# A change to a kernel

A Trainium2 kernel in raw Bass. Each change is traced through the code before it is run; then its result is given, and at the end why.

## The inputs

From the reference program:

~~~python
kernel_name = 'mk_conv_preact_d4_conv_nchw128_r2_8325ff'
~~~

The reference program's inputs, by name, type and shape:

~~~text
x: float32 [4, 64, 48, 48]
L0_conv_dw_w: float32 [64, 1, 3, 3]
L0_conv_dw_b: float32 [64]
L0_conv_ln_g: float32 [64]
L0_conv_ln_b: float32 [64]
L0_conv_w_off: float32 [64, 72]
L0_conv_b_off: float32 [72]
L0_conv_w_mask: float32 [64, 36]
L0_conv_b_mask: float32 [36]
L0_conv_w_in: float32 [64, 64]
L0_conv_b_in: float32 [64]
L0_conv_w_out: float32 [64, 64]
L0_conv_b_out: float32 [64]
L0_conv_bn_g: float32 [64]
L0_conv_bn_b: float32 [64]
L0_conv_bn_mean: float32 [64]
L0_conv_bn_var: float32 [64]
L1_conv_off_w0: float32 [18, 64, 3, 3]
L1_conv_off_b0: float32 [18]
L1_conv_dw0: float32 [64, 64, 3, 3]
L1_conv_db0: float32 [64]
L1_conv_off_w1: float32 [18, 64, 3, 3]
L1_conv_off_b1: float32 [18]
L1_conv_dw1: float32 [64, 64, 3, 3]
L1_conv_db1: float32 [64]
L1_conv_wg_w1: float32 [8, 128]
L1_conv_wg_b1: float32 [8]
L1_conv_wg_w2: float32 [2, 8]
L1_conv_wg_b2: float32 [2]
L1_conv_gp_w1: float32 [32, 64]
L1_conv_gp_b1: float32 [32]
L1_conv_gp_w2: float32 [32, 32]
L1_conv_gp_b2: float32 [32]
L1_conv_gp_w3: float32 [64, 32]
L1_conv_gp_b3: float32 [64]
L1_conv_cr_w: float32 [64, 64]
L1_conv_cr_b: float32 [64]
L2_conv_w1: float32 [32, 64]
L2_conv_b1: float32 [32]
L2_conv_a1: float32 []
L2_conv_w2: float32 [32, 64]
L2_conv_b2: float32 [32]
L2_conv_a2: float32 []
L2_conv_wa: float32 [64, 64]
L2_conv_ba: float32 [64]
L2_conv_aa: float32 []
L3_conv_W1: float32 [32, 64]
L3_conv_b1: float32 [32]
L3_conv_W2: float32 [36864, 32]
L3_conv_b2: float32 [36864]
~~~

## The kernel

This version passes the check below. Parts that the changes do not touch are left out, as marked.

~~~python
import concourse.bass as bass
from concourse import mybir
from contextlib import ExitStack, contextmanager
F32 = mybir.dt.float32
U32 = mybir.dt.uint32
ALU = mybir.AluOpType
ACT = mybir.ActivationFunctionType
AX = mybir.AxisListType
NB, C, HH, WW = 4, 64, 48, 48
PIX = HH * WW
COLS = 2 * PIX
PT = 128
TPI = PIX // PT
# ... lines 14 to 17 left out
IH, IW = 4, 6
WH, WX = IH + 6, IW + 6
# ... lines 20 to 23 left out
CH = ROWS * WW
CPI = HH // ROWS
TPC = CH // PT
# ... lines 27 to 31 left out
HID = 32
# ... lines 33 to 43 left out
        before, self.off, self.n = self.n, self.n + i * per, 0
# ... lines 45 to 55 left out
def load_stage(nc, k):
# ... lines 57 to 81 left out
    for h in range(2):
        r = slice(64 * h, 64 * h + 64)
# ... lines 84 to 92 left out
    with nc.Block() as block:
# ... lines 94 to 102 left out
        def _(pool):
# ... lines 104 to 107 left out
            pool.memset(k["ones"][:, :], 1.0).then_inc(cleared, 1)
            pool.wait_ge(cleared, 1)
    return loads
def vector_setup(nc, k):
    ctx = k["ctx"]
    steps = signal(k, "setup_steps")
    rooted = signal(k, "bn_rooted")
    with nc.Block() as block:
# ... lines 116 to 120 left out
        def _(v):
            step = Chain(v, steps)
# ... lines 123 to 129 left out
            step(v.reciprocal(bn[:, 1:2], bn[:, 0:1]))
# ... lines 131 to 134 left out
def group_norm(nc, k, tag, padded, loads=()):
    ctx = k["ctx"]
    x, xn, xp, st = k["x"], k["xn"], k["xp"], k["stats"]
    ps = k["psum"]
    sums = signal(k, tag + "_sums")
# ... lines 140 to 145 left out
    steps = signal(k, tag + "_steps")
    loaded = signal(k, tag + "_loaded")
    x3 = x[:, :].rearrange("p (b n) -> p b n", b=2)
    with nc.Block() as block:
        @block.vector
        def _(v):
            step = Chain(v, steps)
            v.tensor_reduce(st[:, 0:2], x3, AX.X, ALU.add).then_inc(sums, 1)
# ... lines 154 to 157 left out
            step(v.reciprocal(st[:, 10:12], st[:, 8:10]))
# ... lines 159 to 162 left out
        def _(pe):
            pe.wait_ge(sums, 1)
# ... lines 165 to 168 left out
        def _(act):
# ... lines 170 to 175 left out
            if padded:
                for b in range(2):
                    act.wait_ge(normed, b + 1)
                    act.activation(xp[:, b, 1:HH + 1, 1:WW + 1],
                                   xn[:, PIX * b:PIX * b + PIX].rearrange("p (y x) -> p y x", y=HH), ACT.Copy)
# ... lines 181 to 189 left out
def offsets0(nc, k, om):
    ctx, ps, xp, xn = k["ctx"], k["psum"], k["xp"], k["xn"]
# ... lines 192 to 194 left out
    S = {n: signal(k, "off0_" + n) for n in
         ("conv_ps", "conv", "mean_ps", "cent", "sq", "var_ps", "root", "z", "gelu", "om_ps", "om",
          "proj_ps", "proj", "steps", "cleared")}
# ... lines 198 to 205 left out
    with nc.Block() as block:
        @block.tensor
        def _(pe):
# ... lines 209 to 214 left out
            def chunk(b2, r, after):
# ... lines 216 to 229 left out
                for t in range(TPC):
                    mm = pe.matmul(p_om[:, t, 0:2 * OM], gel[:, PT * t:PT * t + PT], k["wom"][:, :],
# ... lines 232 to 260 left out
        def _(v):
            step = Chain(v, S["steps"])
            for b2 in range(2):
                with v.Fori(0, CPI) as r, step.body(r, 1, CPI):
# ... lines 265 to 268 left out
                    step(v.reciprocal(inv, root))
# ... lines 270 to 279 left out
def window_counts(nc, k, om):
    ctx, ps, st = k["ctx"], k["psum"], k["small"]
    S = {n: signal(k, "wide_" + n) for n in ("top", "turned", "steps", "flag")}
    with nc.Block() as block:
        @block.vector
        def _(v):
            step = Chain(v, S["steps"])
# ... lines 287 to 296 left out
def window_weights(nc, k, om, hp, hn, A, parts, rest, tmp):
    ctx = k["ctx"]
    S = {n: signal(k, "ww_" + n) for n in
         ("shifted", "exped", "steps", "hats", "ready", "prod", "used", "a", "part", "cleared")}
# ... lines 301 to 315 left out
    POOLED = (1, 4, 7)
    with nc.Block() as block:
        @block.scalar
        def _(act):
# ... lines 320 to 323 left out
            for q in range(3):
                for u in range(W):
                    act.wait_ge(S["a"], 1 + (W * (q - 1) + u + 1 if q else 0))
                    act.activation(parts[:, :, u, q, :, :], by_row((A, rest, A)[q], u), ACT.Copy)\
# ... lines 328 to 339 left out
        def _(v):
            step = Chain(v, S["steps"])
# ... lines 342 to 348 left out
            step(v.reciprocal(top, top))
# ... lines 350 to 355 left out
            own = [q for q in range(9) if q not in POOLED]
            for n in range(9):
                q = own[n - (n + 1) // 3] if n % 3 != 2 else POOLED[n // 3]
# ... lines 359 to 370 left out
                elif n % 3 == 2:
# ... lines 372 to 381 left out
def window_taps(nc, k, parts, att, pr, tail):
    ps, xq, x = k["psum"], k["xproj"], k["x"]
    BF = mybir.dt.bfloat16
    S = {n: signal(k, "wt_" + n) for n in
         ("turned", "at", "spread", "prod", "sum1", "sum2", "acc", "gated", "gate", "added")}
# ... lines 387 to 402 left out
    with nc.Block() as block:
        @block.gpsimd
        def _(pool):
            def chunk(b2, r, n, first, last):
# ... lines 407 to 414 left out
        def _(act):
            def keep(n, u):
                act.wait_ge(S["turned"], n * W + (u + 1))
                act.activation(att[0:R, CH * u:CH * u + CH], p_t[u % 2], ACT.Copy).then_inc(S["at"], 1)
            def gate(n):
                act.wait_ge(S["acc"], n * W + 2 * W)
                act.wait_ge(S["added"], n + 1)
# ... lines 422 to 424 left out
            def chunk(b2, r, n, first, last):
                for u in range(W):
# ... lines 427 to 429 left out
                    if u == 1 and not first:
# ... lines 431 to 436 left out
        def _(pe):
            def turn(n, u):
                pe.wait_ge(S["at"], n * W + (u if u else 1))
                for t in range(TPC):
                    mm = pe.transpose(p_t[u % 2][:, PT * t:PT * t + PT],
                                      flat[:, bass.ds(n * (TPC * W * R) + (t * W * R + u * R), R)], k["identb"][:, :])
                mm.then_inc(S["turned"], 1)
            def gather_sums(n, u):
# ... lines 445 to 449 left out
                pe.matmul(p_y, k["wout"][:, :], prod[u][4], start=False, stop=(u == W - 1)).then_inc(S["acc"], 1)
            def chunk(b2, r, n, first, last):
                for u in range(W):
# ... lines 453 to 461 left out
                    elif not first:
                        gather_sums(n - 1, u + 3)
            pe.sem_inc(S["added"], 1)
# ... lines 465 to 473 left out
        def _(v_):
            def finish(n):
# ... lines 476 to 479 left out
                v_.tensor_tensor(xs, xs, yb[0], ALU.add).then_inc(S["added"], 1)
            def chunk(b2, r, n, first, last):
                for u in range(W):
                    v_.wait_ge(S["acc"], n * W + (u + 1))
# ... lines 484 to 489 left out
                    if u == 2 and not first:
                        finish(n - 1)
            v_.sem_inc(S["acc"], W)
            walk(v_, chunk)
            finish(2 * CPI - 1)
def pixels_out(nc, k, tag, window, buf, loads=()):
    ps = k["psum"]
# ... lines 497 to 501 left out
    S = {n: signal(k, tag + "_" + n) for n in ("xs", "turned", "pp", "stored0", "stored1", "loaded", "xs0")}
# ... lines 503 to 507 left out
    with nc.Block() as block:
# ... lines 509 to 532 left out
        def _(act):
            for b2, r, n, par in turns(act):
                act.wait_ge(S["turned"], n + 2)
                act.wait_ge(S[f"stored{par}"], (n + (1 - par)) * 16)
                act.activation(pp[par], p_x[par], ACT.Copy).then_inc(S["pp"], 1)
# ... lines 538 to 554 left out
def quads(nc, k, tag, groups):
    ctx = k["ctx"]
    A = k["arena"]
# ... lines 558 to 571 left out
    with nc.Block() as block:
# ... lines 573 to 581 left out
        def _(act):
            for bb in range(2):
# ... lines 584 to 586 left out
                copy(act, lambda o, i: act.activation(o, i, ACT.Copy), 1).then_inc(spread, 1)
# ... lines 588 to 612 left out
def places(nc, k, tag, om, base, goff, idx, frac, ns, xfirst, tmp, mask):
    ctx = k["ctx"]
    steps = signal(k, tag + "_steps")
# ... lines 616 to 620 left out
    with nc.Block() as block:
        @block.vector
        def _(v):
            step = Chain(v, steps)
            if mask is not None:
# ... lines 626 to 633 left out
                step(v.reciprocal(top, top))
# ... lines 635 to 653 left out
            for b2 in range(2):
                for h in range(2):
# ... lines 656 to 658 left out
                    v.scalar_tensor_tensor(dst, src, float(G if mask is not None else 1), gb, ALU.mult, ALU.add)
            v.memset(idx[:, M:M + 2, :], 0)
        if mask is not None:
# ... lines 662 to 666 left out
def sample(nc, k, tag, idx, frac, mask, ns, xfirst, row, first):
    ctx, ps = k["ctx"], k["psum"]
    A = k["arena"]
    gat = [A[:, ns * row * i:ns * row * (i + 1)].rearrange("p (s n) -> p s n", s=ns) for i in range(2)]
    at = 2 * ns * row
    w4 = A[:, at:at + 2 * ns * 4].rearrange("p (h s q) -> p h s q", h=2, q=4)
    at += 8 * ns
    S = {n: signal(k, f"{tag}_{n}") for n in
         ("idx0", "idx1", "got0", "got1", "turn", "summed0", "summed1", "turned", "turned_sb",
          "taken", "prod", "act", "add", "steps", "steps_act")}
    stage = k["istage"]
    table = k["tab"].rearrange("r (i n) -> (r i) n", n=row)
    sumw = 128 if first else ns * C
    n_sum = 1 if first else 2
    acc = A[:, at:at + n_sum * sumw].rearrange("p (u n) -> p u n", u=n_sum)
    at += n_sum * sumw
    turned = A[:, at:at + (128 if first else TAPS * 128)]
    at += 128 if first else TAPS * 128
# ... lines 685 to 687 left out
    with nc.Block() as block:
# ... lines 689 to 701 left out
        def _(v):
            step = Chain(v, S["steps"])
# ... lines 704 to 707 left out
            with v.Fori(0, NT) as i, step.body(i, per, NT):
                f4 = frac[:, bass.ds(i * 2, 2), :].rearrange("p t (s a) -> p t s a", a=2)
                wy, wx = (f4[:, :, :, 1], f4[:, :, :, 0]) if xfirst else (f4[:, :, :, 0], f4[:, :, :, 1])
                m = mask[:, bass.ds(i * 2, 2), :] if first else k["ones"][:, 0:1].unsqueeze(2).to_broadcast([128, 2, ns])
# ... lines 712 to 718 left out
                for h in range(2):
# ... lines 720 to 722 left out
                    n = row // 4
# ... lines 724 to 726 left out
                    if first:
                        if h == 0:
                            v.wait_ge(S["taken"], i + 1)
                        v.tensor_reduce(
                            acc[:, 0, 64 * h:64 * h + 64].rearrange("p (g n) -> p g n", g=G),
                            gat[h].rearrange("p (g s) (q n) -> p g n (s q)", g=G, n=n), AX.X, ALU.add)\
                            .then_inc(S[f"summed{h}"], 1)
                    else:
                        v.wait_ge(S["taken"], i * 2 + h + 1)
                        v.tensor_reduce(acc[:, h, :].rearrange("p (s n) -> p s n", n=C),
                                        gat[h].rearrange("p s (q n) -> p s n q", n=n), AX.X, ALU.add)\
                            .then_inc(S[f"summed{h}"], 1)
                if first:
                    v.wait_ge(S["act"], i + 1)
                    xs = k["x"][:, bass.ds(i * PT, PT)]
                    v.tensor_tensor(yb[:, 0:128], yb[:, 0:128], yb[:, 128:256], ALU.mult).then_inc(S["prod"], 1)
                    v.wait_ge(S["prod"], i + 1)
                    v.tensor_tensor(xs, xs, yb[:, 0:128], ALU.add).then_inc(S["add"], 1)
        if first:
            @block.tensor
            def _(pe):
                pe.sem_inc(S["taken"], 1)
                with pe.Fori(0, NT) as i:
                    pe.wait_ge(S["summed0"], i + 2)
                    pe.wait_ge(S["summed1"], i + 2)
                    pe.transpose(ps[:, 0:128], acc[:, 0, :], k["ident"][:, :]).then_inc(S["taken"], 1)
# ... lines 753 to 756 left out
            def _(act):
                act.sem_inc(S["add"], 1)
                with act.Fori(0, NT) as i:
                    act.wait_ge(S["taken"], i + 2)
                    act.activation(turned, ps[:, 0:128], ACT.Copy).then_inc(S["turned_sb"], 1)
# ... lines 762 to 767 left out
        else:
            sc = k["sc"]
            @block.tensor
            def _(pe):
                pe.sem_inc(S["taken"], 2)
                with pe.Fori(0, NT) as i:
                    for h in range(2):
                        n = i * 2 + h + 1
                        pe.wait_ge(S[f"summed{h}"], i + 2)
                        for m in range(TAPS):
                            mm = pe.transpose(ps[:, 128 * m:128 * m + 128], acc[:, h, 128 * m:128 * m + 128],
# ... lines 779 to 786 left out
            def _(act):
                with act.Fori(0, NT) as i:
                    for h in range(2):
                        n = i * 2 + h + 1
                        act.wait_ge(S["taken"], n + 2)
                        act.activation(turned, ps[:, 0:TAPS * 128], ACT.Copy).then_inc(S["turned_sb"], 1)
                        act.wait_ge(S["prod"], n)
                        act.activation(sc[:, h, bass.ds(i * PT, PT)], ps[:, 2048:2176], ACT.Identity,
# ... lines 795 to 798 left out
def offsets1(nc, k, raw, o3, w):
    ps, xp = k["psum"], k["xp"]
    NP = CPI // 2
# ... lines 802 to 804 left out
    S = {n: signal(k, "off1_" + n) for n in ("conv_ps", "raw", "rep_ps", "y", "hi", "dropped", "o3", "ones")}
    p_c = [[ps[:, 512 * (2 * par + h):512 * (2 * par + h) + CH] for h in range(2)] for par in range(2)]
    p_y = [[ps[0:R3, 512 * (4 + 2 * h + c):512 * (4 + 2 * h + c) + CH] for c in range(2)] for h in range(2)]
    raws = raw.rearrange("p (h b i n) -> p h b i n", h=2, b=2, i=NP)
    pairs = [(b2, i, b2 * NP + i) for b2 in range(2) for i in range(NP)]
    four = [(h, c) for h in range(2) for c in range(2)]
    with nc.Block() as block:
        @block.gpsimd
        def _(pool):
            pool.memset(o3, 1.0).then_inc(S["ones"], 1)
            pool.wait_ge(S["ones"], 1)
            for b2, i, n in pairs:
                for e, (h, c) in enumerate(four):
                    pool.wait_ge(S["dropped"], 8 * n + 4 + e + 1)
                    r = 2 * i + c
                    cols = slice((2 * h + b2) * PIX + r * CH, (2 * h + b2) * PIX + r * CH + CH)
# ... lines 821 to 847 left out
        def _(act):
# ... lines 849 to 853 left out
            for b2, i, n in pairs:
                if n == 0:
                    keep(b2, i, n)
                for q in range(2):
                    for e, (h, c) in enumerate(four):
# ... lines 859 to 862 left out
                        act.activation(hi[h][c], y[h][c], ACT.Copy).then_inc(S["hi"], 1)
# ... lines 864 to 878 left out
def widest1(nc, k, raw):
    ps, st, n = k["psum"], k["small"], 128
    S = {n_: signal(k, "wide1_" + n_) for n_ in ("top", "turned", "steps", "flag")}
    with nc.Block() as block:
        @block.vector
        def _(v):
            step = Chain(v, S["steps"])
# ... lines 886 to 893 left out
def turn_offsets1(nc, k, raw, om, w):
    ps, d = k["psum"], k["dram"]
    NO = 2 * NO1
    NP = CPI // 2
    xs = w[:, 0:2 * CH].rearrange("p (h n) -> p h n", h=2)
    raws = raw.rearrange("p (h b m) -> p h b m", h=2, b=2)
    S = {n: signal(k, "to1_" + n) for n in ("xs", "turned", "om", "cleared", "loaded")}
    def turns(eng):
        for b2 in range(2):
            with eng.Fori(0, NP) as i:
                yield b2, i, b2 * NP + i + 1
    with nc.Block() as block:
        @block.scalar
        def _(act):
            act.sem_inc(S["turned"], 2)
            for b2, i, n in turns(act):
                act.wait_ge(S["turned"], n * 2)
                act.activation(xs, raws[:, :, b2, bass.ds(i * CH, CH)], ACT.Copy).then_inc(S["xs"], 1)
        @block.tensor
        def _(pe):
            pe.sem_inc(S["om"], 1)
            for n in range(1, 2 * NP + 1):
                pe.wait_ge(S["xs"], n)
                for c in range(2):
                    pe.wait_ge(S["om"], (n - 1) * 2 + (c + 1))
                    own = slice(64 * c, 64 * c + NO1)
                    for t in range(TPC):
                        for h in range(2):
                            mm = pe.transpose(ps[:, NO * t + NO1 * h:NO * t + NO1 * h + NO1],
                                              xs[own, h, PT * t:PT * t + PT], k["ident"][own, own])
# ... lines 924 to 944 left out
def windows1(nc, k, o3, bmat, win, sc, smp, tmp):
    ps = k["psum"]
    S = {n: signal(k, "win_" + n) for n in
         ("loaded0", "loaded1", "spread", "abs", "hat_x", "z", "b", "pe_turn", "pool_turn", "clamped_v", "sampled", "kept", "conv", "sc")}
# ... lines 949 to 965 left out
    POOLED = [(0, 3), (3, 6), (6, 9), (9, 12), (12, 14), (14, 16), (16, 17)]
    assert FIRST + PAIRS + TAPS == S1
    with nc.Block() as block:
# ... lines 969 to 982 left out
        def _(pe):
            def gen(pe, n, par, mul):
                for s in range(S1):
# ... lines 986 to 991 left out
                    if mul is not None:
                        mul(s)
            def mul(pe, n, par, part):
# ... lines 995 to 1012 left out
                elif part >= PAIRS:
# ... lines 1014 to 1030 left out
        def _(act):
            def gen(act, n, par, mul):
                for s in range(S1):
# ... lines 1034 to 1037 left out
                    if mul is not None:
                        mul(s)
            def mul(act, n, par, part):
                part -= FIRST
                if 0 <= part < PAIRS:
# ... lines 1043 to 1046 left out
                    act.activation(S4[:, :, IH * band:IH * band + IH, 2 * IW * pair:2 * IW * pair + 2 * IW],
                                   pq[part % 2].rearrange("p (s y x) -> p s y x", s=TAPS, y=IH), ACT.Copy)\
# ... lines 1049 to 1053 left out
        def _(v_):
            def gen(v_, n, par, mul):
                for s in range(S1):
# ... lines 1057 to 1066 left out
                    if s == S1 - 1:
                        v_.wait_ge(S["z"], c + 2)
                        own = bmat[par][:, CH * s:CH * s + CH]
                        v_.tensor_scalar(own, own, 0.0, None, ALU.max).then_inc(S["clamped_v"], 1)
                    if mul is not None:
# ... lines 1072 to 1093 left out
def fuse1(nc, k):
    ctx, ps = k["ctx"], k["psum"]
    sc, xn, x, st = k["sc"], k["xn"], k["x"], k["small"]
    S = {n: signal(k, "fuse_" + n) for n in
         ("v", "pe", "act", "steps", "mix_ps", "mixed", "gated", "added", "gsteps")}
# ... lines 1099 to 1111 left out
    with nc.Block() as block:
        @block.vector
        def _(v):
            step = Chain(v, S["steps"])
# ... lines 1116 to 1126 left out
            step(v.reciprocal(st[0:4, 15:16], st[0:4, 14:15]))
# ... lines 1128 to 1138 left out
            v.sem_inc(S["added"], 2)
            for b2, r, n, par in turns(v):
                v.wait_ge(S["mix_ps"], n)
                xs = x[:, bass.ds(r * CH + b2 * PIX, CH)]
                v.tensor_tensor(xs, xs, p_mix[par], ALU.add).then_inc(S["added"], 1)
                v.wait_ge(S["added"], n + 2)
# ... lines 1145 to 1173 left out
        def _(act):
# ... lines 1175 to 1188 left out
            for b2 in range(2):
                for h in range(2):
                    r = slice(64 * h, 64 * h + 64)
                    act.activation(st[r, 36 + b2:37 + b2], gate[r, 2 * h + b2:2 * h + b2 + 1], ACT.Copy)\
                        .then_inc(S["gsteps"], 1)
            act.wait_ge(S["gsteps"], 4)
            act.activation(st[:, 38:40], st[:, 36:38], ACT.Copy,
# ... lines 1196 to 1205 left out
def project2(nc, k, work, at, q4, k4, qp, kp, ones, loaded):
    ps, xn, al, neg = k["psum"], k["xn"], k["alphas"], k["neg"]
    S = {n: signal(k, "proj2_" + n) for n in
         ("e_ps", "e_split", "e_out", "v_ps", "v_biased", "v_split", "v_out", "ones", "steps")}
    buf = [work[:, CH * i:CH * i + CH] for i in range(14)]
# ... lines 1211 to 1214 left out
    four = (q4, k4)
    def chunks():
        for n in range(2 * CPI):
            yield n, n % 2, CH * n, slice(TPC * n, TPC * n + TPC)
    with nc.Block() as block:
        @block.gpsimd
        def _(pool):
            pool.memset(ones, 1.0).then_inc(S["ones"], 1)
            pool.wait_ge(S["ones"], 1)
            for h in range(2):
                pool.memset(kp[64 * h + HID:64 * h + HID + 1, :], 1.0).then_inc(S["ones"], 1)
                pool.wait_ge(S["ones"], 2 + h)
            pool.memset(k["xp_flat"], 0.0).then_inc(S["ones"], 1)
            pool.wait_ge(S["ones"], 4)
        @block.tensor
        def _(pe):
            for i in range(CPI):
                if i >= 2:
                    pe.wait_ge(S["e_split"], 2 * (i - 1))
                for e in range(2):
                    for b2 in range(2):
                        mm = pe.matmul(p_e[i % 2][e][64 * b2:64 * b2 + 64, :], k["l2w"][:, 64 * e:64 * e + 64],
                                       xn[:, PIX * b2 + CH * i:PIX * b2 + CH * i + CH], start=True, stop=True)
                    mm.then_inc(S["e_ps"], 1)
            for n, par, at_col, _ in chunks():
                if n >= 2:
                    pe.wait_ge(S["v_biased"], n - 1)
                for t in range(TPC):
                    mm = pe.matmul(p_v[par][:, PT * t:PT * t + PT], xn[:, at_col + PT * t:at_col + PT * t + PT],
                                   k["waT"][:, :], start=True, stop=True)
                mm.then_inc(S["v_ps"], 1)
        @block.scalar
        def _(act):
            act.wait_ge(S["steps"], 2)
            for i in range(CPI):
                for e in range(2):
                    act.wait_ge(S["e_ps"], 2 * i + e + 1)
                    if i >= 2:
                        act.wait_ge(S["e_out"], 2 * i + e - 3)
                    act.activation(up[i % 2][e], p_e[i % 2][e], ACT.Relu, bias=k["l2b"][:, e:e + 1])
                    act.activation(down[i % 2][e], p_e[i % 2][e], ACT.Relu, scale=-1.0, bias=neg[:, e:e + 1])\
                        .then_inc(S["e_split"], 1)
            for n, par, _, _ in chunks():
                act.wait_ge(S["v_biased"], n + 1)
                if n >= 2:
                    act.wait_ge(S["v_out"], n - 1)
                act.activation(up_v[par], ya[par], ACT.Relu)
                act.activation(down_v[par], ya[par], ACT.Relu, scale=-1.0).then_inc(S["v_split"], 1)
        @block.vector
        def _(v):
            v.tensor_scalar(neg[:, 0:2], k["l2b"][:, :], -1.0, None, ALU.mult).then_inc(S["steps"], 1)
            v.tensor_scalar(neg[:, 2:5], al[:, :], -1.0, None, ALU.mult).then_inc(S["steps"], 1)
            v.wait_ge(S["steps"], 2)
            for i in range(CPI):
                for e in range(2):
                    v.wait_ge(S["e_split"], 2 * i + e + 1)
                    v.scalar_tensor_tensor(four[e][:, CH * i:CH * i + CH], down[i % 2][e], neg[:, 2 + e:3 + e],
                                           up[i % 2][e], ALU.mult, ALU.add).then_inc(S["e_out"], 1)
            def biased(n, par):
                v.wait_ge(S["v_ps"], n + 1)
                if n >= 2:
                    v.wait_ge(S["v_split"], n - 1)
                v.tensor_tensor(ya[par].rearrange("p (t c) -> p t c", c=C), p_v[par].rearrange("p (t c) -> p t c", c=C),
                                k["ba"][:, :].unsqueeze(1).to_broadcast([128, 2 * TPC, C]), ALU.add)\
                    .then_inc(S["v_biased"], 1)
            biased(0, 0)
            for n, par, _, tiles in chunks():
                if n + 1 < 2 * CPI:
                    biased(n + 1, 1 - par)
                v.wait_ge(S["v_split"], n + 1)
                v.scalar_tensor_tensor(at[:, tiles, :].rearrange("p t c -> p (t c)"), down_v[par], neg[:, 4:5],
                                       up_v[par], ALU.mult, ALU.add).then_inc(S["v_out"], 1)
        @block.sync
        def _(sp):
            sp.wait_ge(S["e_out"], 2 * CPI)
            for u in range(NB):
                b2, h = divmod(u, 2)
                for src, dst in ((k4, kp), (q4, qp)):
                    sp.dma_start(dst[64 * h:64 * h + HID, PIX * b2:PIX * b2 + PIX], src[HID * u:HID * u + HID, :])\
                        .then_inc(loaded, 16)
# ... lines 1295 to 1314 stand in the diff
    BLOCKS = 2 * CPI
    PERIODS = BLOCKS * NP
    NM = 3 * CPI
# ... lines 1318 to 1325 stand in the diff
    def p_scores(g):
        return p_s[g % 2 if g >= 2 * LAST else 0]
    def turning(p):
        ib, kk = divmod(p, 2 * NP)
        return kk == TURN and ib + 1 < CPI
    def summing(p):
        return p >= NP and p % NP == SUM
    def maximum(p):
        return LEAD + p if LEAD + p < MAXIMA else None
    with nc.Block() as block:
        @block.sync
        def _(sp):
            for ib in range(CPI):
                sp.wait_ge(S["row"], ib + 1)
                for u in range(NB):
                    b2, h = divmod(u, 2)
                    sp.dma_start(qp[64 * h + HID:64 * h + HID + 1, PIX * b2 + CH * ib:PIX * b2 + CH * ib + CH],
                                 mrow[3 * u:3 * u + 3, :]).then_inc(S["row_set"], 16)
        @block.tensor
        def _(pe):
            def maxima(m):
                ib, r = divmod(m, NM)
                a, jc = divmod(r, CPI)
                buffers = 1 if m >= LEAD else 2
                if m >= buffers:
                    pe.wait_ge(S["reduced"], m + 1 - buffers)
                for u in range(NB):
                    own = slice(HID * u, HID * u + HID)
                    mm = pe.matmul(p_m(m)[:, u, :], q4[own, CH * ib + PT * a:CH * ib + PT * a + PT],
                                   k4[own, CH * jc:CH * jc + CH], start=True, stop=True)
                mm.then_inc(S["pairs"], 1)
            def turn(ib, issued):
                pe.wait_ge(S["maxima"], ib + 1)
# ... lines 1359 to 1369 stand in the diff
                b2, j = divmod(r, NJ)
                if r == 0:
                    pe.wait_ge(S["row_set"], 16 * NB * (ib + 1))
                buffers = 2 if g > 2 * LAST else 1
                if g >= buffers:
                    pe.wait_ge(S["probs"], g + 1 - buffers)
                if g == 2 * LAST + 1:
                    pe.wait_ge(S["reduced"], MAXIMA)
                for h in range(2):
                    own = slice(64 * h, 64 * h + HID + 1)
                    for i in range(2):
                        key = PIX * b2 + PT * j + 64 * i
                        mm = pe.matmul(p_scores(g)[64 * i:64 * i + 64, h, :], kp[own, key:key + 64],
                                       qp[own, PIX * b2 + CH * ib:PIX * b2 + CH * ib + CH], start=True, stop=True)
                mm.then_inc(S["scores"], 1)
            def values(g):
                blk, j = divmod(g, NJ)
                b2 = blk % 2
                pe.wait_ge(S["probs"], g + 1)
                if j == 0 and blk:
                    pe.wait_ge(S["both_out"], blk)
                for i in range(2):
                    for h in range(2):
                        mm = pe.matmul(p_o[64 * h:64 * h + 64, i, :],
                                       at[64 * i:64 * i + 64, b2 * TPI + j, 64 * h:64 * h + 64],
                                       pt[g % SLOTS][64 * i:64 * i + 64, CH * h:CH * h + CH],
                                       start=(j == 0), stop=(j == NJ - 1), skip_group_check=True)
                mm.then_inc(S["values"], 1)
            for m in range(NM):
                maxima(m)
            turn(0, NM)
            pe.wait_ge(S["row"], 1)
            for m in range(NM, LEAD):
                maxima(m)
            pe.wait_ge(loaded, 16 * 2 * NB)
            pe.wait_ge(S["reduced"], LEAD)
            for p in range(PERIODS):
                new = p and p % NP == 0
                issued = min(LEAD + p, MAXIMA)
                m = maximum(p)
                scores(2 * p)
                if p > LAST:
                    values(2 * p - 2)
                    if summing(p):
                        sums(p // NP - 1, issued)
                    scores(2 * p + 1)
                    values(2 * p - 1)
                    continue
                if new:
# ... lines 1419 to 1439 stand in the diff
        @block.scalar
        def _(act):
            def probs(g):
                act.wait_ge(S["scores"], g + 1)
# ... lines 1444 to 1450 stand in the diff
                act.wait_ge(S["values"], NJ * (blk + 1))
                if blk:
                    act.wait_ge(S["added"], blk)
                act.activation(both.rearrange("p (h n) -> p h n", h=2), p_o, ACT.Copy).then_inc(S["both_out"], 1)
            def keep_sums(blk):
# ... lines 1456 to 1486 stand in the diff
            def reduce(m):
                ib, r = divmod(m, NM)
                a, jc = divmod(r, CPI)
                v.wait_ge(S["pairs"], m + 1)
                if r == 0 and ib:
                    v.wait_ge(S["maxima"], ib)
                v.tensor_reduce(part.rearrange("p (a u j) -> p a u j", a=3, u=NB)[:, a, :, jc], p_m(m), AX.X, ALU.max)\
                    .then_inc(S["reduced"], 1)
                if r == NM - 1:
                    v.wait_ge(S["reduced"], m + 1)
                    if ib:
                        v.wait_ge(S["turned"], ib)
                    v.tensor_reduce(mx.rearrange("p (u a) -> p u a", u=NB),
                                    part.rearrange("p (a u j) -> p u a j", a=3, u=NB), AX.X, ALU.max, negate=True)\
                        .then_inc(S["maxima"], 1)
            def keep_row(ib):
                v.wait_ge(S["turned"], ib + 1)
# ... lines 1504 to 1525 stand in the diff
            for m in range(NM, LEAD):
                reduce(m)
            for p in range(PERIODS):
                blk, jj = divmod(p, NP)
                if turning(p):
# ... lines 1531 to 1540 stand in the diff
def dynamic3(nc, k):
    ps, x, xp, d = k["psum"], k["x"], k["xp"], k["dram"]
    A = k["arena"]
    QC = C // 4
    w2, b2t = weights3(k)
    n_w = QC * TAPS * C
    at = n_w + TAPS * C
    gen = A[:, at:at + n_w]
    at += n_w
    wb = A[:, at:at + 2 * TAPS * C].rearrange("p (b t o) -> p b t o", b=2, t=TAPS)
    at += 2 * TAPS * C
    hb = A[:, at:at + NB]
    hbd = A[:, at + NB:at + NB + 128]
    gm = k["small"][:, 4:6]
    N_G = n_w // CH
    S = {n: signal(k, "dyn_" + n) for n in
         ("steps", "pooled", "h_ps", "hbd", "gen_ps", "gen_act", "gen_v", "moved0", "moved1", "wb",
          "conv_ps", "added", "stored")}
    p_g = [ps[:, 512 * i:512 * i + CH] for i in range(4)]
    p_c = [[ps[:, 512 * (4 + 2 * par + h):512 * (4 + 2 * par + h) + CH] for h in range(2)] for par in range(2)]
    w3 = w2.rearrange("p (g n) -> p g n", n=CH)
    g3 = gen.rearrange("p (g n) -> p g n", n=CH)
    NP = CPI // 2
    pairs = [(b2, i, b2 * NP + i) for b2 in range(2) for i in range(NP)]
    four = [(h, c) for h in range(2) for c in range(2)]
    def chunk(b2, i, c):
        return slice((2 * i + c) * CH + b2 * PIX, (2 * i + c) * CH + b2 * PIX + CH)
    with nc.Block() as block:
        @block.sync
        def _(sp):
            sp.wait_ge(S["gen_act"], N_G // 2)
            sp.wait_ge(S["gen_v"], N_G // 2)
            for b2 in range(2):
                for h in range(2):
                    for q in range(4):
                        b = 2 * h + b2
                        sp.dma_start(wb[64 * h + QC * q:64 * h + QC * q + QC, b2, :, :],
                                     gen[32 * q + b:32 * q + b + 1, :]
                                     .rearrange("a (c t o) -> a c t o", c=QC, t=TAPS)).then_inc(S[f"moved{b2}"], 16)
            for b2, i, n in pairs:
                for e, (h, c) in enumerate(four):
                    sp.wait_ge(S["added"], 4 * n + e + 1)
                    sp.dma_start(d["out"].rearrange("b c y x -> b c (y x)")[2 * h + b2, :, (2 * i + c) * CH:(2 * i + c + 1) * CH],
                                 x[64 * h:64 * h + 64, chunk(b2, i, c)]).then_inc(S["stored"], 16)
            sp.wait_ge(S["stored"], 2 * 2 * CPI * 16)
        @block.tensor
        def _(pe):
            pe.wait_ge(S["pooled"], 1)
            for h in range(2):
                r = slice(64 * h, 64 * h + 64)
                mm = pe.matmul(ps[:, 512 * (6 + h):512 * (6 + h) + 2], k["w31T"][r, :], gm[r, :],
                               start=True, stop=True)
            mm.then_inc(S["h_ps"], 1)
            pe.wait_ge(S["hbd"], 4)
            for g in range(N_G):
                if g >= 4:
                    pe.wait_ge(S[("gen_act", "gen_v")[g % 2]], g // 2 - 1)
                pe.matmul(p_g[g % 4], hbd, w3[:, g, :], start=True, stop=True).then_inc(S["gen_ps"], 1)
            for b2, i, n in pairs:
                pe.wait_ge(S["wb"], b2 + 1)
                if n >= 2:
                    pe.wait_ge(S["added"], 4 * (n - 1))
                for t in range(TAPS):
                    for h, c in four:
                        mm = pe.matmul(p_c[n % 2][h][64 * c:64 * c + 64, :].rearrange("p (y x) -> p y x", y=ROWS),
                                       wb[64 * h:64 * h + 64, b2, t, :],
                                       chunk_window(xp[64 * h:64 * h + 64], b2, 2 * i + c, t),
                                       start=(t == 0), stop=(t == TAPS - 1))
                mm.then_inc(S["conv_ps"], 1)
        @block.scalar
        def _(act):
            for g in range(0, N_G, 2):
                act.wait_ge(S["gen_ps"], g + 1)
                act.activation(g3[:, g, :], p_g[g % 4], ACT.Copy).then_inc(S["gen_act"], 1)
        @block.vector
        def _(v):
            step = Chain(v, S["steps"])
            step(v.memset(hbd, 0.0))
            step(pooled_norm(v, k, gm))
            v.tensor_tensor(gm, gm, k["stats"][:, 10:12], ALU.mult).then_inc(S["pooled"], 1)
# ... lines 1621 to 1624 left out
            for q in range(4):
                r = slice(32 * q, 32 * q + 32)
# ... lines 1627 to 1634 left out
            for b2, i, n in pairs:
                v.wait_ge(S["conv_ps"], n + 1)
                for h, c in four:
                    xs = x[64 * h:64 * h + 64, chunk(b2, i, c)]
                    v.tensor_tensor(xs, xs, p_c[n % 2][h][64 * c:64 * c + 64, :], ALU.add).then_inc(S["added"], 1)
# ... lines 1640 to 1657 left out
def program(nc, dram):
    with ExitStack() as ctx:
# ... lines 1660 to 1666 left out
        for name, shape in [("vec", [128, len(V64)]), ("dw", [128, TAPS]), ("ident", [128, 128]),
# ... lines 1668 to 1675 left out
                            ("eps", [128, 1]), ("ones", [128, 1]), ("dwdiag", [128, TAPS, 128]), ("bn", [128, 6]),
# ... lines 1677 to 1689 left out
        AR = 32500
# ... lines 1691 to 1707 left out
        with nc.If(wide < WIDE):
# ... lines 1709 to 1712 left out
            A = arena[:, at:at + M * G * W * W]
# ... lines 1714 to 1800 left out
        ones = arena[:, low:low + C]
        work = arena[:, low + C:AR]
        loaded = signal(k, "halves_loaded")
        project2(nc, k, work, at, q4, k4, qp, kp, ones, loaded)
        attend2(nc, k, at, q4, k4, qp, kp, ones, loaded, work)
# ... lines 1806 to 1808 left out
        group_norm(nc, k, "gn3", True, [(w2, dram["W2"])] + [(b2t[64 * h:64 * h + 64, :], dram["b2"]) for h in range(2)])
        dynamic3(nc, k)
def yield_places(nc, k, tag, om, idx, frac, mask, ns, xfirst, low, AR):
# ... lines 1812 to 1821 left out
    A = k["arena"]
# ... lines 1823 to 1827 left out
def kernel(**inputs):
# ... lines 1829 to 1832 left out
    I = {n: np.asarray(a) for n, a in inputs.items()}
# ... lines 1834 to 1875 left out
    row = np.arange(R3) % NO1
    tap, axis = row // 2 % TAPS, row % 2
# ... lines 1878 to 1881 left out
    half, i, j = (v.ravel() for v in np.meshgrid(range(2), range(WH), range(IW), indexing="ij"))
    own = -np.stack([i, IW * half + j])[np.arange(NO1) % 2][None]
    spread = np.repeat((row[:, None] == np.arange(NO1))[:, :, None], KW, 2)
    a["sel1"] = np.concatenate([spread, own]).astype(ml_dtypes.bfloat16)
    a["rep1"] = (np.arange(128)[:, None] % 64 == row).astype(f)
    a["W2"] = L3["W2"].reshape(C, C, TAPS, HID).transpose(3, 1, 2, 0).reshape(HID, 4, -1).transpose(1, 0, 2)\
        .reshape(128, -1)
    a["b2"] = L3["b2"].reshape(C, C, TAPS).transpose(1, 2, 0).reshape(C, -1)
    pix = np.arange(PIX).reshape(TPI, PT).T
# ... lines 1891 to 1909 left out
~~~

## The check

Each version is built for the chip and then run in the instruction-level simulator with its race detector on. The run must end, and the outputs must be finite and agree with the reference within bounds. A version can fail by a data race, a semaphore race, a deadlock, NaN or inf, wrong values, a read of memory that it has not written, or a refusal by the build. The simulator fills memory that was never written with NaN and refuses most reads of bytes that still belong to an earlier tile.

## Change 1, to the kernel above

~~~diff
--- before.py
+++ after.py
@@ -1295,20 +1295,23 @@
 def attend2(nc, k, at, q4, k4, qp, kp, ones, loaded, work):
     ps, x = k["psum"], k["x"]
     W2 = 2 * CH
-    SLOTS = 6
+    SLOTS = 8
     pt = [work[:, W2 * i:W2 * i + W2] for i in range(SLOTS)]
     o = W2 * SLOTS
     acc_pool = [work[:, o + W2 * i:o + W2 * i + W2] for i in range(2)]
-    both = work[:, o + 2 * W2:o + 3 * W2]
-    o += 3 * W2
-    total, rec = work[:, o:o + CH], work[:, o + CH:o + 2 * CH]
-    o += 2 * CH
+    acc_v = [work[:, o + W2 * (2 + i):o + W2 * (3 + i)] for i in range(2)]
+    both = work[:, o + 4 * W2:o + 5 * W2]
+    total = work[:, o + 5 * W2:o + 6 * W2]
+    o += 6 * W2
+    rec = work[:, o:o + CH]
+    o += CH
     part, mx, mrow = work[:, o:o + 72], work[:, o + 72:o + 84], work[0:12, o + 84:o + 212]
     S = {n: signal(k, "att_" + n) for n in
          ("scores", "probs", "values", "pairs", "reduced", "maxima", "turned", "row", "row_set", "pool_added",
-          "sums", "sums_out", "both_out", "steps", "added")}
+          "v_added", "sums", "sums_out", "both_out", "steps", "added")}
     p_s = [ps[:, 1024 * i:1024 * i + 1024].rearrange("p (h n) -> p h n", h=2)[:, :, 0:CH] for i in range(2)]
-    p_sum, p_turn = ps[:, 2048:2048 + CH], ps[0:12, 2560:2560 + PT]
+    p_sum = ps[:, 2048:3072].rearrange("p (i n) -> p i n", i=2)[:, :, 0:CH]
+    p_turn = ps[0:12, 2560:2560 + PT]
     p_o = ps[:, 3072:4096].rearrange("p (h n) -> p h n", h=2)[:, :, 0:CH]
     NJ = TPI
     NP = NJ // 2
@@ -1318,8 +1321,11 @@
     MAXIMA = CPI * NM
     LEAD = NM + 3
     LAST = MAXIMA - LEAD
-    TURN, SUM = NP + 6, 4
-    P_ADDS = NJ - 1
+    TURN, SUM = NP + 6, 3
+    V_TILES = [[7, 8] if blk < BLOCKS - 2 else [2, 3, 6, 7, 10, 11, 14, 15] for blk in range(BLOCKS)]
+    P_TILES = [[j for j in range(NJ) if j not in own] for own in V_TILES]
+    V_BEFORE = [sum(len(own) - 1 for own in V_TILES[:blk]) for blk in range(BLOCKS + 1)]
+    P_BEFORE = [sum(len(own) for own in P_TILES[:blk]) for blk in range(BLOCKS + 1)]
     def p_m(m):
         at = 1024 if m >= LEAD else 2048 * (m % 2)
         return ps[:, at:at + 2048].rearrange("p (u n) -> p u n", u=NB)[:, :, 0:CH]
@@ -1359,11 +1365,13 @@
                 pe.wait_ge(S["reduced"], issued)
                 pe.transpose(p_turn, mx, k["ident"][:, :]).then_inc(S["turned"], 1)
             def sums(blk, issued):
-                pe.wait_ge(S["pool_added"], (blk + 1) * P_ADDS)
+                pe.wait_ge(S["pool_added"], P_BEFORE[blk + 1])
                 pe.wait_ge(S["reduced"], issued)
-                for h in range(2):
-                    mm = pe.matmul(p_sum[64 * h:64 * h + 64, :], ones, acc_pool[blk % 2][:, CH * h:CH * h + CH],
-                                   start=True, stop=True)
+                for i in range(2):
+                    own = slice(64 * i, 64 * i + 64)
+                    for h in range(2):
+                        mm = pe.matmul(p_sum[64 * h:64 * h + 64, i, :], ones[own, :],
+                                       acc_pool[blk % 2][own, CH * h:CH * h + CH], start=True, stop=True)
                 mm.then_inc(S["sums"], 1)
             def scores(g):
                 ib, r = divmod(g, 2 * NJ)
@@ -1419,21 +1427,20 @@
                     values(2 * p - 1)
                 if turning(p):
                     turn(p // (2 * NP) + 1, issued)
-                elif summing(p):
-                    sums(p // NP - 1, issued)
                 elif m is not None:
+                    if summing(p - 1):
+                        pe.wait_ge(S["sums_out"], p // NP)
                     maxima(m)
                 scores(2 * p + 1)
                 if p and not new:
                     values(2 * p - 1)
-                if (turning(p) or summing(p)) and m is not None:
-                    if summing(p):
-                        pe.wait_ge(S["sums_out"], p // NP)
-                    else:
-                        pe.wait_ge(S["row"], p // (2 * NP) + 2)
+                if turning(p) and m is not None:
+                    pe.wait_ge(S["row"], p // (2 * NP) + 2)
                     maxima(m)
                 if p < LAST:
                     values(2 * p)
+                if summing(p):
+                    sums(p // NP - 1, min(issued + 1, MAXIMA))
             values(2 * PERIODS - 2)
             values(2 * PERIODS - 1)
             sums(BLOCKS - 1, MAXIMA)
@@ -1444,7 +1451,10 @@
                 if g >= SLOTS:
                     blk, j = divmod(g - SLOTS, NJ)
                     act.wait_ge(S["values"], g - SLOTS + 1)
-                    act.wait_ge(S["pool_added"], blk * P_ADDS + max(1, j))
+                    if j in V_TILES[blk]:
+                        act.wait_ge(S["v_added"], V_BEFORE[blk] + max(1, V_TILES[blk].index(j)))
+                    else:
+                        act.wait_ge(S["pool_added"], P_BEFORE[blk] + max(1, P_TILES[blk].index(j)))
                 act.activation(pt[g % SLOTS].rearrange("p (h n) -> p h n", h=2), p_scores(g), ACT.Exp)\
                     .then_inc(S["probs"], 1)
             def keep(blk):
@@ -1456,31 +1466,34 @@
                 act.wait_ge(S["sums"], blk + 1)
                 if blk:
                     act.wait_ge(S["added"], blk)
-                act.activation(total, p_sum, ACT.Copy).then_inc(S["sums_out"], 1)
+                act.activation(total.rearrange("p (i n) -> p i n", i=2), p_sum, ACT.Copy).then_inc(S["sums_out"], 1)
             for p in range(PERIODS):
                 probs(2 * p)
                 if p and p % NP == 0:
                     keep(p // NP - 1)
+                probs(2 * p + 1)
                 if summing(p):
                     keep_sums(p // NP - 1)
-                probs(2 * p + 1)
             keep(BLOCKS - 1)
             keep_sums(BLOCKS - 1)
         @block.gpsimd
         def _(pool):
             for blk in range(BLOCKS):
-                acc = acc_pool[blk % 2]
-                for q in range(1, NJ):
-                    g = NJ * blk + q
+                acc, own = acc_pool[blk % 2], P_TILES[blk]
+                for q in range(1, len(own)):
+                    g = NJ * blk + own[q]
                     pool.wait_ge(S["probs"], g + 1)
                     if q == 1:
                         if blk >= 2:
                             pool.wait_ge(S["sums"], blk - 1)
-                        first = pt[NJ * blk % SLOTS]
+                        first = pt[(NJ * blk + own[0]) % SLOTS]
                     else:
-                        pool.wait_ge(S["pool_added"], blk * P_ADDS + q - 1)
+                        pool.wait_ge(S["pool_added"], P_BEFORE[blk] + q - 1)
                         first = acc
                     pool.tensor_tensor(acc, first, pt[g % SLOTS], ALU.add).then_inc(S["pool_added"], 1)
+                pool.wait_ge(S["v_added"], V_BEFORE[blk + 1])
+                pool.wait_ge(S["pool_added"], P_BEFORE[blk + 1] - 1)
+                pool.tensor_tensor(acc, acc, acc_v[blk % 2], ALU.add).then_inc(S["pool_added"], 1)
         @block.vector
         def _(v):
             step = Chain(v, S["steps"])
@@ -1504,22 +1517,46 @@
                 if ib:
                     v.wait_ge(S["row_set"], 16 * NB * ib)
                 v.tensor_copy(mrow, p_turn).then_inc(S["row"], 1)
-            def invert(blk):
-                v.wait_ge(S["sums_out"], blk + 1)
-                v.reciprocal(rec, total).then_inc(S["steps"], 1)
+            def add(blk, q):
+                own, acc = V_TILES[blk], acc_v[blk % 2]
+                g = NJ * blk + own[q]
+                v.wait_ge(S["probs"], g + 1)
+                if q == 1:
+                    if blk >= 2:
+                        v.wait_ge(S["pool_added"], P_BEFORE[blk - 1])
+                    first = pt[(NJ * blk + own[0]) % SLOTS]
+                else:
+                    v.wait_ge(S["v_added"], V_BEFORE[blk] + q - 1)
+                    first = acc
+                v.tensor_tensor(acc, first, pt[g % SLOTS], ALU.add).then_inc(S["v_added"], 1)
+            def invert(blk, half):
+                if half == 0:
+                    v.wait_ge(S["sums_out"], blk + 1)
+                    v.tensor_tensor(total[:, 0:CH], total[:, 0:CH], total[:, CH:W2], ALU.add).then_inc(S["steps"], 1)
+                    v.wait_ge(S["steps"], 5 * blk + 1)
+                own = slice(CH // 2 * half, CH // 2 * half + CH // 2)
+                v.reciprocal(rec[:, own], total[:, own]).then_inc(S["steps"], 1)
             def join(blk):
                 v.wait_ge(S["both_out"], blk + 1)
                 v.tensor_tensor(both[:, 0:CH], both[:, 0:CH], both[:, CH:W2], ALU.add).then_inc(S["steps"], 1)
             def divide(blk):
-                v.wait_ge(S["steps"], 3 * blk + 2)
+                v.wait_ge(S["steps"], 5 * blk + 4)
                 v.tensor_tensor(rec, rec, both[:, 0:CH], ALU.mult).then_inc(S["steps"], 1)
             def add_x(blk):
                 ib, b2 = divmod(blk, 2)
-                v.wait_ge(S["steps"], 3 * blk + 3)
+                v.wait_ge(S["steps"], 5 * blk + 5)
                 xs = x[:, PIX * b2 + CH * ib:PIX * b2 + CH * ib + CH]
                 v.tensor_tensor(xs, xs, rec, ALU.add).then_inc(S["added"], 1)
                 v.wait_ge(S["added"], blk + 1)
-            ENDING = [invert, join, divide, add_x]
+            def ending(blk, part_of):
+                if part_of < 2:
+                    invert(blk, part_of)
+                elif part_of == 2:
+                    join(blk)
+                elif part_of == 3:
+                    divide(blk)
+                else:
+                    add_x(blk)
             for m in range(NM):
                 reduce(m)
             keep_row(0)
@@ -1531,10 +1568,13 @@
                     keep_row(p // (2 * NP) + 1)
                 if maximum(p) is not None:
                     reduce(maximum(p))
-                if SUM <= jj < SUM + 4 and blk:
-                    ENDING[jj - SUM](blk - 1)
-            for part_of in ENDING:
-                part_of(BLOCKS - 1)
+                if SUM < jj <= SUM + 5 and blk:
+                    ending(blk - 1, jj - SUM - 1)
+                for q in range(1, len(V_TILES[blk])):
+                    if jj == V_TILES[blk][q] // 2 + 1:
+                        add(blk, q)
+            for part_of in range(5):
+                ending(BLOCKS - 1, part_of)
 def weights3(k):
     A, n = k["arena"], C // 4 * TAPS * C
     return A[:, 0:n], A[:, n:n + TAPS * C]
~~~

### Trace

1. Hunks in order.
- Layout: SLOTS 6 to 8, `acc_v` added, `total` widened to W2, semaphore `v_added` added, `p_sum` now two halves in banks 4 and 5.
- Tables: SUM 4 to 3; V_TILES, P_TILES, V_BEFORE, P_BEFORE replace P_ADDS.
- PE `sums`: four matmuls by key half, with a new pool_added target.
- PE loop: `sums` moves to the end of its period; the `sums_out` wait moves to the next period's `maxima`.
- ACT: the slot wait is split by adder; `keep_sums` copies both halves and follows `probs(2 * p + 1)`.
- Pool: only P_TILES, then a closing add of `acc_v`.
- Vector: `add`, two-part `invert`, five steps per block, new schedule.

2. Constants. q4 chunks of CH with 3 tiles of 128 (NM = 3*CPI, `a=3`) give CH=384, CPI=6, W2=768, NJ=18, NP=9, BLOCKS=12, PERIODS=108, MAXIMA=108, LEAD=21, LAST=87, TURN=15, SUM=3.

3. Space. Old use of `work` was 4608+2304+768+212 = 7892 columns. The new use is 6144+4608+384+212 = 11348. `low` is left out. By shape, at, q4, k4, qp and kp take 2304+2304+2304+4608+4608 = 16128 columns; with `ones` and the new work this makes 27540 of 32500. The W2 weights are loaded only in the later gn3. The exact value of `low` is unseen, but nothing printed shows an overflow. The regions are disjoint: acc_pool at o, acc_v at o+2*W2, both at o+4*W2, total at o+5*W2, then rec.

4. Counts. V_TILES is [7,8] for blocks 0 to 9 and eight tiles for 10 and 11. V_BEFORE adds len-1 per block: 1 each, then 7. P_BEFORE adds len(own), 16 or 10: len-1 tile adds plus the closing add. Block 0: pool adds q=1..15, waits `P_BEFORE[blk + 1] - 1` = 15, and the closing add makes 16. PE waits 16. The numbers agree, and each semaphore has one incrementing engine.

5. Can ACT overwrite a `pt` slot still being read? For g=15 the old tile is 7, a V tile with index 0: wait v_added 0+max(1,0)=1, the add that read tiles 7 and 8. For g=16, tile 8, index 1: again 1. For g=8, tile 0, pool index 0: pool_added 1, the add reading tiles 0 and 1. Tile 17 has pool index 15, so 15, and add q=15 reads it. In block 10, tile 14 has index 6, and add q=6 reads it. `act.wait_ge(S["values"], g - SLOTS + 1)` still covers PE. No slot is reused early.

6. Accumulators. V rewrites `acc_v[blk % 2]` after `P_BEFORE[blk - 1]`, which includes the closing add of blk-2, its only reader. Pool rewrites acc_pool after `sums` reaches blk-1, meaning block blk-2 was multiplied. The pool's closing add waits both for its own last add and for `V_BEFORE[blk + 1]`. Each V add after the first waits on the previous one. Every read-after-write has a semaphore.

7. `first` operands: V reads tile own[0] after waiting for probs of own[1], a later count from the same engine, so it is written. Are all V adds issued? Periods are own[q]//2+1: tile 8 at jj=5; tiles 3, 6, 7, 10, 11, 14, 15 at 2, 4, 4, 6, 6, 8, 8, in q order. All lie below 9.

8. PSUM tiling of `sums`. Row tile i (partitions 64i) writes only bank 4+i; column tile h writes partitions 64h. The Trainium skill, on PSUM, warns that different row tiles must not write one bank at the same time. Here the two row tiles have different banks, so that hazard is absent. `start=True` clears each bank and quadrant pair once. Operands `ones[own, :]` and `acc_pool[...][own, ...]` share partitions. The two halves are summed later in `total`.

9. Banks 4 and 5 also hold `p_m` (columns 1024 to 3071 for m >= LEAD), and bank 5 holds `p_turn`. At p=12 PE issues maxima(33), then later sums(0, min(33+1,108)=34). V's reduce(33) is the 34th reduction, so all issued maxima have been read. At p=13 maxima(34) first waits `sums_out` 13//9=1, which keep_sums(0) gives. The last early case is p=84: sums(8), and at p=85 a wait for 9 before maxima(106).

10. Turn against the wider sum. turning(p) needs p%18==15; sums come at p%9==3, so p=13 has already waited for the ACT read before p=15 transposes into bank 5. The following sums at p=21 come after `pe.wait_ge(S["row"], ...)` at p=15. The odd case is p=87, where m is None and that row wait is skipped. Can sums(9) at p=93 hit bank 5 while V copies `p_turn`? scores(180) at p=90 waits row_set 16*4*6, and sync issues those DMAs after `row` reaches 6. The copy is over.

11. Late periods: sums(9) at p=93 and sums(10) at p=102 have no explicit `sums_out` wait. Could sums(10) overwrite while ACT still copies sums(9)? It waits P_BEFORE[11], hence the closing pool add of block 10, hence V's adds at p=98, which follow `v.wait_ge(S["sums_out"], blk + 1)` with blk=9 at p=94 on V's queue. That chain orders it. The same holds for sums(11), through invert(10,0) at p=103. Late scores use banks 0 to 3 and values 6 and 7, so ACT's copy meets no PE write.

12. Deadlock, middle block b. At p=9b+3 PE issues both scores and then sums(b-1). ACT runs probs(18b+6), probs(18b+7), then keep_sums; PE's values(18b+6) needs only the first. The pool's closing add of b-1 needs tile 17's probs and V's add at the previous jj=5, both earlier. V reduces at p=9b+3 before any ending. At p=9b+4 PE waits sums_out; ACT gives it after `added` b-1, made at the preceding jj=8. V at jj=4 reduces, then inverts. No cycle.

13. For p=93, sums precedes scores(187) while ACT does probs(187) before keep_sums(9). PE's sums needs no later ACT work, so it goes on to scores(187), and ACT follows. The later tail keeps that order. keep(b) at p=9(b+1) waits `added` b, set by add_x(b-1) at p=9b+8, and PE's first values of the next block wait for both_out; V at 9b+8 needs only maxima already issued.

14. Steps: total add gives 5b+1, reciprocals 5b+2 and 5b+3, join 5b+4, divide waits 5b+4 and gives 5b+5, add_x waits 5b+5. The second reciprocal reads `total` after 5b+1 was waited for. ACT rewrites `total` and `both` only after `added`, which follows divide. Printed code makes no `step(...)` call here, so Chain adds nothing to the count. The five parts sit at jj 4 to 8, and block 11 is finished by `for part_of in range(5)`.

15. Operands: Vector and Pool adds are SBUF fp32 from partition 0; Pool touches no PSUM; ACT reads two banks with the stride already used for p_o. All new names are bound before use.

16. Weighing: every traced dependence closes. The riskiest new access is the second sum half in bank 5 beside `p_turn` and late p_m; the waits `sums_out`, `row_set` and reduced close it. What remains open is the unseen `low` and the added semaphore. The forecast is a pass.

Verdict before the run: it passes the check (chance of passing: 88 in 100).

### Result

The version passed the check. It also gave the right result on a Trainium2 chip.

## Why change 1 passed

A near version failed with a data race:

~~~text
PsumBankConflict: PSUM bank conflict (core 0): PE WRITE(ps) and the earlier DVE READ(ps) both use PSUM bank 4, partitions 0-31, and nothing orders them: the earlier instruction is DVE instruction #1596 and engine PE is only synchronized with DVE instructions through #1595.
Prior Instruction I-12306 : DVE TensorReduce wait:S[att_pairs]>=34 out=[dt.float32@arena_sb_set+29683:[[32500, 128], [6, 4]]] in=[dt.float32@ps_set+1024:[[4096, 128], [512, 4], [1, 384]]] op=AluOpType.max axis=AxisListType.X  update:S[att_reduced]++1
[cut]
~~~

From that version to this one:

~~~diff
--- before.py
+++ after.py
@@ -1441,5 +1441,5 @@
                     values(2 * p)
                 if summing(p):
-                    sums(p // NP - 1, issued)
+                    sums(p // NP - 1, min(issued + 1, MAXIMA))
             values(2 * PERIODS - 2)
             values(2 * PERIODS - 1)
~~~

The easiest place to break was PE's `sums`, moved behind `maxima(m)` in its period. For `m >= LEAD`, `p_m` covers columns 1024 to 3071, banks 2 to 5, and `p_sum` takes banks 4 and 5. At p=12, `issued` is min(21+12, 108) = 33, but `maxima(33)` has just been issued as well, so 34 reductions must finish before `sums(0)` writes. `sums(p // NP - 1, min(issued + 1, MAXIMA))` makes `pe.wait_ge(S["reduced"], issued)` wait for 34.

The near version passed plain `issued`, 33. Its message names the DVE TensorReduce with `wait:S[att_pairs]>=34`, which is `reduce(33)`, reading four banks from column 1024. PE is "only synchronized with DVE instructions through #1595", one short of #1596. The PE write is likely the first matmul of `sums(0)`; the message gives it no id.

In the earlier passing kernel the same `issued` call was safe: `elif summing(p)` ran `sums` before that period's `maxima(m)`. The late branch still passes `issued`, which is then 108.

The rule is in the message and the Trainium skill: two engines must not touch one PSUM bank and quadrant at once, and the hardware does not arbitrate. The near version on a chip: not run.

The trace in hindsight. Step 9 decided it: it computed min(33+1,108)=34 and matched it to `reduce(33)`, the very pair in the near message.

Step 3 is false in "this makes 27540 of 32500". The message's output offset 29683 is `part` plus 51 (m=33: a=2, jc=3, so 48+3). `part` begins at 29632, hence `work` at 18496, and the end is 18496+11348 = 29844. The sum was 2304 columns short because step 3 gave `at` 2304 columns, so its 16128 is false too: `at[64 * i:64 * i + 64, b2 * TPI + j, 64 * h:64 * h + 64]` indexes 36 tiles of 128 columns, which is 4608. The five buffers then take 18432 columns, and with the 64 of `ones` that is the 18496 read from the message. The layout still fits.

The pass settles the two doubts of step 16, the unseen `low` and the added semaphore. The late-period orders of steps 10 and 11 hold by the printed waits.

To carry over. When a PSUM write is moved past another producer that shares its banks, recount the wait target to include the item that producer has just issued; a count right before the move can be one short after it.
